# Edge loop: window indices kept across turns on the vector engine, fewer same-engine waits, and reordered tensor and vector work around the logit transpose and the accumulator add

A Trainium2 kernel in raw Bass, reviewed for correctness before it was run.

## The reference

~~~python
import numpy as np
import jax
import jax.numpy as jnp
def _softmax(x, axis=-1):
    return jax.nn.softmax(x, axis=axis)
def _gelu(x):
    return jax.nn.gelu(x, approximate=True)
def _silu(x):
    return jax.nn.silu(x)
def _sigmoid(x):
    return jax.nn.sigmoid(x)
def _layernorm(x, axis=-1, eps=1e-05):
    m = jnp.mean(x, axis=axis, keepdims=True)
    v = jnp.var(x, axis=axis, keepdims=True)
    return (x - m) / jnp.sqrt(v + eps)
def _scatter_add(tgt, idx, src, axis=0):
    return tgt.at[idx].add(src)
def _segment_sum(src, seg, n):
    return jax.ops.segment_sum(src, seg, n)
kernel_name = 'mk_gnn_preln_d1_gnn_r8_a548f8'
def setup_inputs(seed: int=0):
    np.random.seed(seed)
    _w = jnp.asarray
    def _rec_inputs():
        import jax
        import jax.numpy as jnp
        _gk = jax.random.key(seed)
        x = -0.0002117 + 1 * jax.random.normal(jax.random.fold_in(_gk, 1), (6250, 256), jnp.float32)
        _s = jax.random.randint(jax.random.fold_in(_gk, 2), (100000,), 0, 6250, jnp.int32)
        _d = jax.random.randint(jax.random.fold_in(_gk, 3), (100000,), 0, 6250, jnp.int32)
        _loop = jnp.arange(6250, dtype=jnp.int32)
        src = jnp.concatenate([_s, _d, _loop])
        dst = jnp.concatenate([_d, _s, _loop])
        _o = jnp.argsort(dst, stable=True)
        src = src[_o]
        dst = dst[_o]
        edge_attr_32 = jax.random.uniform(jax.random.fold_in(_gk, 12), (206250, 32), jnp.float32, 0.0, 1)
        return (x, src, dst, edge_attr_32)
    x, src, dst, edge_attr_32 = _rec_inputs()
    def _L0_gnn_setup():
        import jax, jax.numpy as jnp
        import numpy as np
        N = 12500
        E = 200000
        D_NODE = 256
        D_MSG = 128
        D_RBF = 32
        H = 8
        D_HEAD = D_MSG // H
        key = jax.random.key(seed)
        ks = jax.random.split(key, 12)
        x = jax.random.normal(ks[0], (N, D_NODE), dtype=jnp.float32)
        rbf = jax.random.uniform(ks[1], (E, D_RBF), dtype=jnp.float32)
        dst = jax.random.randint(ks[2], (E,), 0, N)
        r = jax.random.randint(ks[3], (E,), 1, N)
        src = (dst + r) % N
        edge_index = jnp.stack([src, dst]).astype(jnp.int64)
        batch = jnp.zeros((N,), dtype=jnp.int64)
        s = 0.05
        W_n2m = jax.random.normal(ks[4], (D_MSG, D_NODE), dtype=jnp.float32) * s
        W_r2m = jax.random.normal(ks[5], (D_MSG, D_RBF), dtype=jnp.float32) * s
        Wl = jax.random.normal(ks[6], (D_MSG, D_MSG), dtype=jnp.float32) * s
        bl = jnp.zeros((D_MSG,), dtype=jnp.float32)
        Wr = jax.random.normal(ks[7], (D_MSG, D_MSG), dtype=jnp.float32) * s
        br = jnp.zeros((D_MSG,), dtype=jnp.float32)
        We = jax.random.normal(ks[8], (D_MSG, D_MSG), dtype=jnp.float32) * s
        att = jax.random.normal(ks[9], (H, D_HEAD), dtype=jnp.float32) * s
        bias = jnp.zeros((D_MSG,), dtype=jnp.float32)
        W_m2n = jax.random.normal(ks[10], (D_NODE, D_MSG), dtype=jnp.float32) * s
        return {'x': x, 'rbf': rbf, 'edge_index': edge_index, 'batch': batch, 'W_n2m': W_n2m, 'W_r2m': W_r2m, 'Wl': Wl, 'bl': bl, 'Wr': Wr, 'br': br, 'We': We, 'att': att, 'bias': bias, 'W_m2n': W_m2n}
    _L0_gnn_all = _L0_gnn_setup()
    _L0_gnn_in = {k: v for k, v in _L0_gnn_all.items() if k in ('W_n2m', 'W_r2m', 'Wl', 'bl', 'Wr', 'br', 'We', 'att', 'bias', 'W_m2n')}
    del _L0_gnn_all
    return {'x': x, 'src': src, 'dst': dst, 'edge_attr_32': edge_attr_32, 'L0_gnn_W_n2m': _L0_gnn_in['W_n2m'], 'L0_gnn_W_r2m': _L0_gnn_in['W_r2m'], 'L0_gnn_Wl': _L0_gnn_in['Wl'], 'L0_gnn_bl': _L0_gnn_in['bl'], 'L0_gnn_Wr': _L0_gnn_in['Wr'], 'L0_gnn_br': _L0_gnn_in['br'], 'L0_gnn_We': _L0_gnn_in['We'], 'L0_gnn_att': _L0_gnn_in['att'], 'L0_gnn_bias': _L0_gnn_in['bias'], 'L0_gnn_W_m2n': _L0_gnn_in['W_m2n']}
def reference(x, src, dst, edge_attr_32, L0_gnn_W_n2m, L0_gnn_W_r2m, L0_gnn_Wl, L0_gnn_bl, L0_gnn_Wr, L0_gnn_br, L0_gnn_We, L0_gnn_att, L0_gnn_bias, L0_gnn_W_m2n):
    import jax
    import jax.numpy as jnp
    def _L0_gnn_ref(x, rbf, edge_index, batch, W_n2m, W_r2m, Wl, bl, Wr, br, We, att, bias, W_m2n):
        import jax, jax.numpy as jnp
        import numpy as np
        N = 12500
        E = 200000
        D_NODE = 256
        D_MSG = 128
        D_RBF = 32
        H = 8
        D_HEAD = D_MSG // H
        n = x.shape[0]
        h, d = att.shape
        xm = x @ W_n2m.T
        ea = rbf @ W_r2m.T
        src, dst = (edge_index[0], edge_index[1])
        deg = jax.ops.segment_sum(jnp.ones((ea.shape[0],), ea.dtype), dst, num_segments=n)
        loop_attr = jax.ops.segment_sum(ea, dst, num_segments=n) / jnp.maximum(deg, 1.0)[:, None]
        loop_idx = jnp.arange(n, dtype=src.dtype)
        src_f = jnp.concatenate([src, loop_idx])
        dst_f = jnp.concatenate([dst, loop_idx])
        ea_f = jnp.concatenate([ea, loop_attr], axis=0)
        xl = (xm @ Wl.T + bl).reshape(n, h, d)
        xr = (xm @ Wr.T + br).reshape(n, h, d)
        e = (ea_f @ We.T).reshape(-1, h, d)
        u = jax.nn.leaky_relu(xl[src_f] + xr[dst_f] + e, 0.2)
        logits = jnp.einsum('ehd,hd->eh', u, att)
        mx = jax.ops.segment_max(logits, dst_f, num_segments=n)
        p = jnp.exp(logits - mx[dst_f])
        denom = jax.ops.segment_sum(p, dst_f, num_segments=n)
        alpha = p / denom[dst_f]
        msg = xl[src_f] * alpha[:, :, None]
        out = jax.ops.segment_sum(msg, dst_f, num_segments=n).reshape(n, h * d) + bias
        return out @ W_m2n.T
    edge_index = jnp.stack([src, dst])
    batch0 = jnp.zeros((6250,), jnp.int32)
    h = jnp.maximum(_layernorm(x, axis=-1), 0.0)
    x = x + _L0_gnn_ref(h, edge_attr_32, edge_index, batch0, L0_gnn_W_n2m, L0_gnn_W_r2m, L0_gnn_Wl, L0_gnn_bl, L0_gnn_Wr, L0_gnn_br, L0_gnn_We, L0_gnn_att, L0_gnn_bias, L0_gnn_W_m2n)
    return x
_drawn_inputs = setup_inputs
def setup_inputs(seed=0):
    import zlib
    import numpy as np
    out = dict(_drawn_inputs(seed))
    spreads = {'L0_gnn_bl': (0.0, 0.1), 'L0_gnn_br': (0.0, 0.8), 'L0_gnn_bias': (0.0, 0.1)}
    factors = {'edge_attr_32': 8.0,
     'L0_gnn_W_r2m': 8.0,
     'L0_gnn_Wr': 8.0,
     'L0_gnn_We': 8.0,
     'L0_gnn_att': 8.0}
    for name, (base, spread) in spreads.items():
        noise = np.random.default_rng([zlib.crc32(name.encode()), seed]).standard_normal(out[name].shape)
        drawn = base * np.exp(spread * noise) if base else spread * noise
        out[name] = jnp.asarray(drawn.astype(out[name].dtype))
    for name, factor in factors.items():
        out[name] = (out[name] * factor).astype(out[name].dtype)
    return out
~~~

## The kernel before

This version passed the check below.

Parts that the change does not touch are left out, as marked.

~~~python
from contextlib import ExitStack
import numpy as np
import concourse.bass as bass
from concourse import mybir
FP32, BF16, I32 = mybir.dt.float32, mybir.dt.bfloat16, mybir.dt.int32
ALU, ACT, AX = mybir.AluOpType, mybir.ActivationFunctionType, mybir.AxisListType
P = 128
N, D_NODE, D_MSG, D_RBF, HEADS = 6250, 256, 128, 32, 8
D_HEAD = D_MSG // HEADS
E = 206250
TILES = 4
GROUP = TILES * P
GROUPS = -(-E // GROUP)
OVERLAP = GROUPS * GROUP - E
WINDOWS = -(-N // P)
LAST_ROWS = N - (WINDOWS - 1) * P
STEPS = GROUPS + WINDOWS - 1
CHUNKS = -(-GROUPS // P)
ROW = D_MSG + HEADS
PARTS = 3
HC = D_HEAD + 1
MSG = HEADS * HC
CNT = MSG + 1
AGG = CNT + D_RBF
MAXIMA = TILES * HEADS
FILLED = 72
BIG = 2.0 ** 100
NO_NODE = 1 << 20
X_LIMIT = 60.0
EPS = 1e-5
SLOPE = 0.2
RING = 8
UNROLL = 8
META = 3 * TILES
XCHUNKS = 6
WRING = 4
FB = 7
FBATCH = WINDOWS // FB
# ... lines 39 to 48 left out
def inside(j, count):
    return not isinstance(j, int) or 0 <= j < count
def one(k):
    return slice(k, k + 1) if isinstance(k, int) else bass.DynSlice(k, 1)
def parts_of(parts, w, i):
    return parts[:, one(w), i].rearrange("p a d -> p (a d)")
def settled(eng, value):
    return value if isinstance(value, int) else eng.snap(eng.to_reg(value))
def high(words):
    return words.bitcast(BF16).rearrange("p (c two) -> p c two", two=2)[:, :, 1]
def at(tile, w):
    if isinstance(w, int):
        return tile[:, w]
    return tile[:, bass.DynSlice(w, 1), :].rearrange("p a d -> p (a d)")
def gat_kernel(nc, x, src, dst, edge_attr, W_n2m, W_r2m, Wl, bl, Wr, br, We, att, bias, W_m2n, out):
    xl_table = nc.dram_tensor("xl_table", (WINDOWS * P, ROW), FP32, kind="Internal").ap()
    xr_table = nc.dram_tensor("xr_table", (WINDOWS * P, ROW), FP32, kind="Internal").ap()
    meta_dram = nc.dram_tensor("meta_dram", (GROUPS, P, META), I32, kind="Internal").ap()
    starts_dram = nc.dram_tensor("starts_dram", (GROUPS, TILES, P), FP32, kind="Internal").ap()
    with ExitStack() as ctx:
        def sb(name, shape, dt=FP32):
            return ctx.enter_context(nc.sbuf_tensor(name, shape, dt))
# ... lines 71 to 82 left out
        banks = ctx.enter_context(nc.psum_tensor("banks", [P, 8, 512], FP32))
# ... lines 84 to 94 left out
def prologue(nc, banks, xl_table, meta_dram, starts_dram, inputs,
# ... lines 96 to 101 left out
    with ExitStack() as ctx:
        def sb(name, shape, dt=FP32):
            return ctx.enter_context(nc.sbuf_tensor(name, shape, dt))
        def sem(name):
            return ctx.enter_context(nc.semaphore(name))
# ... lines 107 to 194 left out
        def _(pool):
            nc.gpsimd.memset(ones[:], 1.0).then_inc(ones_ready, 1)
            nc.gpsimd.memset(ident[:], 0.0).then_inc(ident_zero, 1)
            nc.gpsimd.memset(x_sb[:, full_w, :], 0.0).then_inc(x_tail_zero, 1)
            nc.gpsimd.memset(masked[:], NO_NODE).then_inc(mask_ready, 1)
# ... lines 200 to 206 left out
            pool.wait_ge(ident_ready, 1)
            nc.gpsimd.tensor_copy(ident16[:], ident[:]).then_inc(ident16_ready, 1)
        @block.scalar
        def _(act):
# ... lines 211 to 240 left out
            for w, s, _ in sweep(act, -2, WRING, WINDOWS - 2, WINDOWS + 2, WRING):
                if inside(w + 2, WINDOWS):
                    if inside(w, WINDOWS):
                        act.wait_ge(hT_done, w + 1)
                    nc.scalar.activation(h[:, s % 2], at(x_sb, w + 2), ACT.Relu, bias=shift[:, one(w + 2)],
                                         scale=rstd[:, one(w + 2)]).then_inc(h_ready, 1)
                if inside(w - 1, WINDOWS):
                    act.wait_ge(lr_ready, w)
# ... lines 249 to 255 left out
        def _(pe):
# ... lines 257 to 259 left out
            for i in range(3):
                nc.tensor.transpose(wps[0][:, i * P:(i + 1) * P], Wlre[:, i], ident[:]).then_inc(wT_done, 1)
            for i in range(2):
                nc.tensor.transpose(wps[1][:, i * P:(i + 1) * P], Wout[:, i], ident[:]).then_inc(wT_done, 1)
            pe.wait_ge(lasts_ready, 1)
            nc.tensor.matmul(cps[0:WINDOWS, 0:GROUPS], ones[0:1, 0:WINDOWS], lasts[:], start=True, stop=True
# ... lines 266 to 282 left out
            for w, s, _ in sweep(pe, -1, WRING, WINDOWS - 2, WINDOWS, WRING):
                if inside(w + 1, WINDOWS):
# ... lines 285 to 288 left out
                    nc.tensor.transpose(hT_ps[n][:, 0:P], h[:, n, 0:P], ident[:])
                    nc.tensor.transpose(hT_ps[n][:, P:2 * P], h[:, n, P:2 * P], ident[:]).then_inc(hT_done, 1)
                if inside(w, WINDOWS):
                    pe.wait_ge(hT_ready, w + 1)
# ... lines 293 to 299 left out
        def _(dve):
            dve.wait_ge(groups_in, 16 * (2 * CHUNKS + 3))
            for c in range(CHUNKS):
# ... lines 303 to 317 left out
                nc.vector.tensor_scalar(starts_b[0:r, c % 2, :, 1:P].rearrange("g t p -> g p t"), e[:, 0:P - 1, :],
                                        -BIG, None, ALU.mult).then_inc(starts_ready, 1)
                dve.wait_ge(starts_ready, c + 1)
                nc.vector.tensor_scalar(e[:, 0:P - 1, :], e[:, 0:P - 1, :], BIG, None, ALU.mult).then_inc(flags_ready, 1)
            for w in range(WINDOWS):
                if w % xc == 0:
# ... lines 324 to 330 left out
            dve.wait_ge(mv_done, WINDOWS)
            nc.vector.tensor_scalar(var_eps[:], mv[:, :, 1], EPS, None, ALU.add).then_inc(var_done, 1)
            dve.wait_ge(iotas_int, 3)
            nc.vector.tensor_copy(iota_n[:], iota_ni[:]).then_inc(iotas_ready, 1)
            nc.vector.tensor_copy(iota_s[:], iota_si[:]).then_inc(iotas_ready, 1)
            nc.vector.tensor_copy(iota_w[:], iota_wi[:]).then_inc(iotas_ready, 1)
            dve.wait_ge(iotas_ready, 3)
            nc.vector.tensor_scalar(bound_w[:], iota_w[:], float(P), None, ALU.mult).then_inc(iotas_ready, 1)
            dve.wait_ge(lasts_in, 32)
            nc.vector.tensor_copy(lasts[:], lasts_i[:]).then_inc(lasts_ready, 1)
# ... lines 341 to 343 left out
            nc.vector.scalar_tensor_tensor(out=shift[:], in0=mv[:, :, 0], scalar=-1.0, in1=rstd[:],
                                           op0=ALU.mult, op1=ALU.mult).then_inc(shift_done, 1)
            dve.wait_ge(wT_done, 5)
            nc.vector.tensor_copy(WlreT[:].rearrange("p i d -> p (i d)"), wps[0][:, 0:3 * P]).then_inc(wT_ready, 1)
# ... lines 348 to 361 left out
            nc.vector.tensor_tensor(Watt[:], Wall[:, :, 0:D_MSG], att_bc[:].unsqueeze(1).broadcast_to([P, 7, D_MSG]),
                                    ALU.mult).then_inc(w_att, 1)
            dve.wait_ge(w_att, 1)
            nc.vector.tensor_reduce(Wshare[:], Watt[:].rearrange("p b (h d) -> p b h d", h=HEADS), AX.X, ALU.add
                                    ).then_inc(w_sum, 1)
            dve.wait_ge(w_sum, 1)
            nc.vector.tensor_scalar(Wall[:, :, D_MSG:ROW], Wshare[:], SLOPE, None, ALU.mult).then_inc(w_share, 1)
            dve.wait_ge(w_share, 1)
            for t in range(TILES):
# ... lines 371 to 378 left out
            dve.wait_ge(counted, 2)
            nc.vector.tensor_scalar(first[:], count[:], float(GROUPS - 1), None, ALU.min).then_inc(clipped, 1)
            dve.wait_ge(clipped, 1)
            nc.vector.tensor_tensor(first_step[:], first[:], iota_w[0:WINDOWS], ALU.add).then_inc(first_ready, 1)
            dve.wait_ge(first_ready, 1)
            nc.vector.tensor_scalar(begun[:], iota_s[:], first_step[:], None, ALU.is_ge).then_inc(begun_ready, 1)
            dve.wait_ge(walk_spread, 1)
            nc.vector.tensor_scalar(base_tab[:], cps[:, 0:STEPS], -1.0, float(P), ALU.add, ALU.mult).then_inc(tabs_ready, 1)
            nc.vector.tensor_scalar(walk[0:1, 0], cps[0:1, 0:STEPS], -1.0, None, ALU.add).then_inc(walk_done, 1)
            dve.wait_ge(walk_done, 1)
            nc.vector.tensor_copy(win_tab[:], walk[0:1, 0]).then_inc(tabs_ready, 1)
            nc.vector.tensor_tensor(walk[0:1, 1], iota_s[0:1, :], walk[0:1, 0], ALU.subtract).then_inc(grp_done, 1)
            dve.wait_ge(grp_done, 1)
            nc.vector.tensor_copy(grp_tab[:], walk[0:1, 1]).then_inc(tabs_ready, 1)
# ... lines 393 to 397 left out
            for w, s, r in sweep(dve, -1, WRING, WINDOWS - 2, WINDOWS + 2, WRING):
# ... lines 399 to 410 left out
                if inside(w - 1, WINDOWS):
                    dve.wait_ge(hi_ready, w)
                    nc.vector.tensor_tensor(rest[:, (s - 1) % WRING], lr_sb[:, (s - 1) % WRING, ROW:],
                                            parts_of(xr_parts, w - 1, 0), ALU.subtract).then_inc(rest_ready, 1)
                if inside(w - 2, WINDOWS):
                    dve.wait_ge(mid_ready, w - 1)
                    nc.vector.tensor_tensor(parts_of(xr_parts, w - 2, 2), rest[:, (s - 2) % WRING],
                                            parts_of(xr_parts, w - 2, 1), ALU.subtract).then_inc(lo_ready, 1)
def edge_loop(nc, banks, xl_table, meta_dram, starts_dram, edge_attr,
              xr_parts, ident, ident16, iota_n, att_relu, Wc_diag, base_tab, win_tab, grp_tab, edge_tab,
              acc, node_max):
    with ExitStack() as ctx:
        def sb(name, shape, dt=FP32):
            return ctx.enter_context(nc.sbuf_tensor(name, shape, dt))
        def sem(name):
            return ctx.enter_context(nc.semaphore(name))
# ... lines 427 to 455 left out
        rbfT_ps = banks[:, 2, GROUP // 2:GROUP // 2 + P]
        LT_all, LT_ps = banks[0:FILLED, 3, 0:P], banks[0:MAXIMA, 3, 0:P]
        FT_all, FT_ps = banks[:, 4, 0:FILLED], banks[:, 4, 0:MAXIMA].rearrange("p (t h) -> p t h", h=HEADS)
        ext_all, ext_ps = banks[:, 5, 0:MAXIMA], banks[:, 5, 0:MAXIMA].rearrange("p (t h) -> p t h", h=HEADS)
        M_ps = banks[:, 6, 0:MAXIMA].rearrange("p (t h) -> p t h", h=HEADS)
        U_ps = banks[:, 7, 0:AGG]
        loads = [sem(f"loads{i}") for i in range(RING)]
        gathers = [sem(f"gathers{i}") for i in range(RING)]
        FULL, GATHERED = 3 * 16, TILES * 16
        state_ready, ones_set = sem("state_ready"), sem("ones_set")
        (slot_ready, dist_ready, oh_ready, ohT_done, ohT_ready, rbfT_ready, z_done, z_ready, att_done, sum_done,
         logit_ready, LT_done, scan_done, FT_done, last_ready, last_lo_ready, ext_done, step_done, max_ready,
         fall_ready, max_kept, max_lo_ready, M_done, above_done, centred_ready, weight_ready, shrink_ready,
         attr_ready, msg_ready, agg_done, scaled, added) = map(sem, (
             "slot_ready", "dist_ready", "oh_ready", "ohT_done", "ohT_ready", "rbfT_ready", "z_done", "z_ready",
             "att_done", "sum_done", "logit_ready", "LT_done", "scan_done", "FT_done", "last_ready", "last_lo_ready",
             "ext_done", "step_done", "max_ready", "fall_ready", "max_kept", "max_lo_ready", "M_done", "above_done",
             "centred_ready", "weight_ready", "shrink_ready", "attr_ready", "msg_ready", "agg_done", "scaled", "added"))
        block = ctx.enter_context(nc.Block())
        first, last_turn = -3, STEPS + 3
        looped = (RING - 3, STEPS - 3)
        @block.sync
        def _(sp):
            for k, s, _ in sweep(sp, 0, RING, STEPS, STEPS):
                if inside(k - RING, STEPS):
                    sp.wait_ge(agg_done, k - RING + 1)
                g = sp.value_load(grp_tab[0:1, one(k)], min_val=0, max_val=GROUPS - 1)
                e = sp.value_load(edge_tab[0:1, one(k)], min_val=0, max_val=E - GROUP)
                sp.dma_start(meta[:, s], meta_dram[bass.DynSlice(g, 1)].rearrange("g p m -> p (g m)")
                             ).then_inc(loads[s], 16)
                sp.dma_start(rbf[:, s], edge_attr[bass.DynSlice(e, GROUP), :].rearrange("(p t) k -> p (t k)", t=TILES)
                             ).then_inc(loads[s], 16)
                row = starts_dram[bass.DynSlice(g, 1)].rearrange("g t p -> t g p")
                sp.dma_start(starts[:, s], row.broadcast_to([TILES, HEADS, P])).then_inc(loads[s], 16)
        @block.gpsimd
        def _(pool):
            nc.gpsimd.memset(logit_all[:], 1.0).then_inc(state_ready, 1)
            nc.gpsimd.memset(run_all[:], 0.0).then_inc(state_ready, 1)
            nc.gpsimd.memset(minus_big[:], -BIG).then_inc(state_ready, 1)
            for k, s, r in sweep(pool, 0, RING, STEPS, STEPS):
                full = settled(pool, (r + 1) * FULL)
                pool.wait_ge(state_ready, 3)
                pool.wait_ge(loads[s], full)
                for t in range(TILES):
                    pool.indirect_dma_start(out=xl_g[:, s, t], out_offset=None, in_=xl_table,
                                            in_offset=bass.IndirectOffsetOnAxis(ap=meta[:, s, t:t + 1], axis=0)
                                            ).then_inc(gathers[s], 16)
        @block.tensor
        def _(pe):
            for k, s, r in sweep(pe, first, *looped, last_turn):
                if inside(k + 1, STEPS):
                    w = pe.value_load(win_tab[0:1, one(k + 1)], min_val=0, max_val=WINDOWS - 1)
                if inside(k - 3, STEPS):
                    pe.wait_ge(msg_ready, k - 2)
                    pe.wait_ge(attr_ready, k - 2)
                    if inside(k - 4, STEPS):
                        pe.wait_ge(added, k - 3)
                    for t in range(TILES):
                        mm = nc.tensor.matmul(U_ps, onehot[:, (s - 3) % RING, t], msg[:, (s - 3) % 2, t],
                                              start=t == 0, stop=t == TILES - 1)
                    mm.then_inc(agg_done, 1)
                if inside(k - 1, STEPS):
                    pe.wait_ge(scan_done, k)
                    nc.tensor.transpose(FT_all, run_all[:], ident[0:FILLED, 0:FILLED]).then_inc(FT_done, 1)
                if inside(k - 2, STEPS):
                    pe.wait_ge(max_lo_ready, k - 1)
                    for t in range(TILES):
                        to_edges = onehotT[:, (s - 2) % 4, t * P:(t + 1) * P]
                        nc.tensor.matmul(M_ps[:, t], to_edges, high(new_max[:]), start=True, stop=False)
                        mm = nc.tensor.matmul(M_ps[:, t], to_edges, max_lo[:], start=False, stop=True)
                    mm.then_inc(M_done, 1)
                if inside(k + 1, STEPS):
                    pe.wait_ge(rbfT_ready, k + 2)
                    if inside(k, STEPS):
                        pe.wait_ge(z_ready, k + 1)
                    for t in range(0, TILES, 2):
                        nc.tensor.matmul(z_ps[:, t:t + 2, 0:ROW], rbfT[:, (s + 1) % 2],
                                         Wc_diag[:, t * ROW:(t + 2) * ROW], start=True, stop=False)
                if inside(k + 2, STEPS):
                    pe.wait_ge(oh_ready, k + 3)
                    if inside(k + 1, STEPS):
                        pe.wait_ge(rbfT_ready, k + 2)
                    for t in range(TILES):
                        nc.tensor.transpose(ohT_ps[:, t * P:(t + 1) * P], high(onehot[:, (s + 2) % RING, t]), ident16[:])
                    nc.tensor.transpose(rbfT_ps, rbf[:, (s + 2) % RING], ident[:]).then_inc(ohT_done, 1)
                if inside(k - 1, STEPS):
                    pe.wait_ge(last_lo_ready, k)
                    nc.tensor.matmul(ext_all, ident16[:], minus_big[:], start=True, stop=False)
                    for t in range(TILES):
                        to_nodes = high(onehot[:, (s - 1) % RING, t])
                        flag = high(meta[:, (s - 1) % RING, 2 * TILES + t:2 * TILES + t + 1])
                        nc.tensor.matmul(ext_ps[:, t], to_nodes, flag.broadcast_to([P, HEADS]), start=False, stop=False)
                        nc.tensor.matmul(ext_ps[:, t], to_nodes, high(last_max[:, t]), start=False, stop=False)
                        mm = nc.tensor.matmul(ext_ps[:, t], to_nodes, last_lo[:, t], start=False, stop=t == TILES - 1)
                    mm.then_inc(ext_done, 1)
                if inside(k, STEPS):
                    full = settled(pe, k + 1)
                    pe.wait_ge(state_ready, 3)
                    pe.wait_ge(logit_ready, full)
                    nc.tensor.transpose(LT_all, logit_all[:, s % 2], ident[:]).then_inc(LT_done, 1)
                if inside(k + 1, STEPS):
                    pe.wait_ge(ohT_ready, k + 2)
                    for t in range(TILES):
                        for part in range(PARTS):
                            mm = nc.tensor.matmul(z_ps[:, t, 0:ROW], onehotT[:, (s + 1) % 4, t * P:(t + 1) * P],
                                                  parts_of(xr_parts, w, part),
                                                  start=False, stop=t % 2 == 1 and part == PARTS - 1)
                    mm.then_inc(z_done, 1)
        @block.scalar
        def _(act):
            for k, s, r in sweep(act, first, *looped, last_turn):
                if inside(k + 3, STEPS):
                    s3, r3 = (s + 3) % RING, r + (s + 3) // RING
                    act.wait_ge(loads[s3], (r3 + 1) * FULL)
                    nc.scalar.activation(minus_slot[:], meta[:, s3, TILES:2 * TILES].bitcast(FP32), ACT.Identity,
                                         scale=-1.0, bias=base_tab[:, one(k + 3)]).then_inc(slot_ready, 1)
                if inside(k - 2, STEPS):
                    if inside(k - 4, STEPS):
                        act.wait_ge(agg_done, k - 3)
                    nc.scalar.activation(msg[:, s % 2, :, CNT:AGG],
                                         rbf[:, (s - 2) % RING].rearrange("p (t k) -> p t k", t=TILES), ACT.Copy
                                         ).then_inc(attr_ready, 1)
                if inside(k + 3, STEPS):
                    act.wait_ge(slot_ready, k + 4)
                    for t in range(TILES):
                        nc.scalar.activation(distance[:, t], iota_n[:], ACT.Abs, bias=minus_slot[:, t:t + 1]
                                             ).then_inc(dist_ready, 1)
                if inside(k - 2, STEPS):
                    act.wait_ge(fall_ready, k - 1)
                    nc.scalar.activation(shrink[:, s % 2], fall[:, s % 2], ACT.Exp).then_inc(shrink_ready, 1)
                if inside(k + 3, STEPS):
                    act.wait_ge(dist_ready, (k + 4) * TILES)
                    nc.scalar.activation(onehot[:, (s + 3) % RING], distance[:], ACT.Relu, scale=-1.0, bias=1.0
                                         ).then_inc(oh_ready, 1)
                if inside(k - 2, STEPS):
                    act.wait_ge(centred_ready, k - 1)
                    nc.scalar.activation(msg[:, s % 2, :, 0:MSG].rearrange("p t (h c) -> p t h c", c=HC)[:, :, :, D_HEAD],
                                         centred[:], ACT.Exp).then_inc(weight_ready, 1)
                if inside(k + 2, STEPS):
                    act.wait_ge(ohT_done, k + 3)
                    nc.scalar.activation(onehotT[:, (s + 2) % 4], ohT_ps, ACT.Copy).then_inc(ohT_ready, 1)
                    nc.scalar.activation(rbfT[:, s % 2], rbfT_ps, ACT.Copy).then_inc(rbfT_ready, 1)
        @block.vector
        def _(dve):
            nc.vector.memset(acc[:], 0.0).then_inc(scaled, 1)
            nc.vector.memset(node_max[:], -BIG).then_inc(max_kept, 1)
            nc.vector.memset(msg[:, :, :, MSG:CNT], 1.0).then_inc(ones_set, 1)
            dve.wait_ge(state_ready, 3)
            dve.wait_ge(ones_set, 1)
            for k, s, r in sweep(dve, first, *looped, last_turn):
                if inside(k - 2, STEPS):
                    w = dve.value_load(win_tab[0:1, one(k - 2)], min_val=0, max_val=WINDOWS - 1)
                if inside(k, STEPS):
                    dve.wait_ge(z_done, k + 1)
                    dve.wait_ge(gathers[s], (r + 1) * GATHERED)
                    nc.vector.tensor_tensor(z[:, s % 2], z_ps[:, :, 0:ROW], xl_g[:, s], ALU.add).then_inc(z_ready, 1)
                if inside(k - 2, STEPS):
                    dve.wait_ge(max_ready, k - 1)
                    nc.vector.tensor_tensor(max_lo[:], new_max[:], high(new_max[:]), ALU.subtract
                                            ).then_inc(max_lo_ready, 1)
                    nc.vector.tensor_tensor(fall[:, s % 2], at(node_max, w), new_max[:], ALU.subtract
                                            ).then_inc(fall_ready, 1)
                if inside(k - 1, STEPS):
                    dve.wait_ge(LT_done, k)
                    nc.vector.tensor_tensor_scan(run_max, starts[:, (s - 1) % RING], LT_ps, -BIG, ALU.add, ALU.max
                                                 ).then_inc(scan_done, 1)
                if inside(k - 2, STEPS):
                    dve.wait_ge(fall_ready, k - 1)
                    nc.vector.tensor_scalar(at(node_max, w), new_max[:], 1.0, None, ALU.mult).then_inc(max_kept, 1)
                if inside(k, STEPS):
                    dve.wait_ge(z_ready, k + 1)
                    nc.vector.scalar_tensor_tensor(out=u_att[:], in0=z[:, s % 2, :, 0:D_MSG], scalar=0.0,
                                                   in1=att_relu[:].unsqueeze(1).broadcast_to([P, TILES, D_MSG]),
                                                   op0=ALU.max, op1=ALU.mult).then_inc(att_done, 1)
                if inside(k - 1, STEPS):
                    dve.wait_ge(FT_done, k)
                    flags = meta[:, (s - 1) % RING, 2 * TILES:META].bitcast(FP32)
                    nc.vector.scalar_tensor_tensor(out=last_max[:], in0=flags.unsqueeze(2).broadcast_to([P, TILES, HEADS]),
                                                   scalar=1.0 / BIG, in1=FT_ps, op0=ALU.mult, op1=ALU.mult
                                                   ).then_inc(last_ready, 1)
                if inside(k - 2, STEPS):
                    dve.wait_ge(M_done, k - 1)
                    nc.vector.tensor_tensor(above[:], logit[s % 2], M_ps, ALU.subtract).then_inc(above_done, 1)
                if inside(k - 1, STEPS):
                    dve.wait_ge(last_ready, k)
                    nc.vector.tensor_tensor(last_lo[:], last_max[:], high(last_max[:].rearrange("p t h -> p (t h)")
                                            ).rearrange("p (t h) -> p t h", h=HEADS), ALU.subtract
                                            ).then_inc(last_lo_ready, 1)
                if inside(k - 2, STEPS):
                    dve.wait_ge(above_done, k - 1)
                    nc.vector.tensor_scalar(centred[:], above[:], X_LIMIT, None, ALU.min).then_inc(centred_ready, 1)
                if inside(k, STEPS):
                    dve.wait_ge(att_done, k + 1)
                    nc.vector.tensor_reduce(u_sum[:], u_att[:].rearrange("p t (h d) -> p t h d", d=D_HEAD),
                                            AX.X, ALU.add).then_inc(sum_done, 1)
                if inside(k - 1, STEPS):
                    w_max = dve.value_load(win_tab[0:1, one(k - 1)], min_val=0, max_val=WINDOWS - 1)
                if inside(k - 3, STEPS):
                    w_sum = dve.value_load(win_tab[0:1, one(k - 3)], min_val=0, max_val=WINDOWS - 1)
                    dve.wait_ge(shrink_ready, k - 2)
                    if inside(k - 4, STEPS):
                        dve.wait_ge(added, k - 3)
                    a = acc[:, one(w_sum), 0:MSG].rearrange("p a (h c) -> p (a h) c", c=HC)
                    nc.vector.tensor_tensor(a, a, shrink[:, (s - 3) % 2].unsqueeze(2).broadcast_to([P, HEADS, HC]),
                                            ALU.mult).then_inc(scaled, 1)
                if inside(k, STEPS):
                    dve.wait_ge(sum_done, k + 1)
                    nc.vector.tensor_tensor(logit[s % 2], u_sum[:], z[:, s % 2, :, D_MSG:ROW], ALU.add
                                            ).then_inc(logit_ready, 1)
                if inside(k - 1, STEPS):
                    dve.wait_ge(ext_done, k)
                    nc.vector.tensor_reduce(step_max[:], ext_ps.rearrange("p t h -> p h t"), AX.X, ALU.max
                                            ).then_inc(step_done, 1)
                if inside(k - 2, STEPS):
                    dve.wait_ge(weight_ready, k - 1)
                    m = msg[:, s % 2, :, 0:MSG].rearrange("p t (h c) -> p t h c", c=HC)
                    nc.vector.tensor_tensor(m[:, :, :, 0:D_HEAD],
                                            xl_g[:, (s - 2) % RING, :, 0:D_MSG].rearrange("p t (h d) -> p t h d", d=D_HEAD),
                                            m[:, :, :, D_HEAD:HC].broadcast_to([P, TILES, HEADS, D_HEAD]), ALU.mult
                                            ).then_inc(msg_ready, 1)
                if inside(k - 1, STEPS):
                    dve.wait_ge(step_done, k)
                    dve.wait_ge(max_kept, k)
                    nc.vector.tensor_tensor(new_max[:], step_max[:], at(node_max, w_max), ALU.max).then_inc(max_ready, 1)
                if inside(k - 3, STEPS):
                    dve.wait_ge(agg_done, k - 2)
                    dve.wait_ge(scaled, k - 1)
                    nc.vector.tensor_tensor(at(acc, w_sum), at(acc, w_sum), U_ps, ALU.add).then_inc(added, 1)
def finale(nc, banks, x, xl_table, xr_table, ident, att_relu, Wc_diag, W_outT, bias_col, acc, node_max, out):
    with ExitStack() as ctx:
        def sb(name, shape, dt=FP32):
            return ctx.enter_context(nc.sbuf_tensor(name, shape, dt))
        def sem(name):
            return ctx.enter_context(nc.semaphore(name))
        x_in = sb("x_in", [P, 2, FB, D_NODE])
        xl_in = sb("xl_in", [P, 2, FB, ROW])
        xr_in = sb("xr_in", [P, 2, FB, ROW])
        deg = sb("deg", [P, FB])
        inv_deg = sb("inv_deg", [P, FB])
        mean = sb("mean", [P, FB, D_RBF])
        meanT = sb("meanT", [D_RBF, FB, P])
        u_att = sb("u_att_loop", [P, FB, D_MSG])
        u_sum = sb("u_sum_loop", [P, FB, HEADS])
        loop_logit = sb("loop_logit", [P, FB, HEADS])
        top = sb("top", [P, FB, HEADS])
        falls = sb("falls", [P, 2, FB, HEADS])
# ... lines 702 to 721 left out
        T_ps = banks[:, 0:2].rearrange("p b (w d) -> p (b w) d", d=P)
        z_ps = banks[:, 2:6].rearrange("p b (w d) -> p (b w) d", d=256)
        y_ps = banks[:, 6:8].rearrange("p b (w d) -> p (b w) d", d=D_NODE)
        halves = ((0, 4), (4, FB))
        LOADED = 3 * 16
# ... lines 727 to 759 left out
        def _(pe):
            for b, s, r in sweep(pe, *turns):
                n, n_s = b + 1, (s + 1) % 2
                n_r = r + (s + 1) // 2
                if inside(n, FBATCH):
# ... lines 765 to 767 left out
                    for i in range(FB):
                        mm = nc.tensor.transpose(T_ps[0:D_RBF, i], mean[:, i], ident[:])
                    mm.then_inc(meanT_done, 1)
                    pe.wait_ge(loaded[n_s], (n_r + 1) * LOADED)
                    if inside(b, FBATCH):
                        pe.wait_ge(logit_done, n)
                    pe.wait_ge(meanT_ready, n + 1)
                    for i in range(FB):
                        nc.tensor.matmul(z_ps[:, i, 0:ROW], ident[:], xl_in[:, n_s, i], start=True, stop=False)
                        nc.tensor.matmul(z_ps[:, i, 0:ROW], ident[:], xr_in[:, n_s, i], start=False, stop=False)
                        mm = nc.tensor.matmul(z_ps[:, i, 0:ROW], meanT[:, i], Wc_diag[0:D_RBF, 0:ROW],
                                              start=False, stop=True)
                    mm.then_inc(z_done, 1)
                if inside(b, FBATCH):
                    pe.wait_ge(gat_done, b + 1)
                    if isinstance(b, int) and b == FBATCH - 1:
                        pe.wait_ge(tail_loaded, 16)
                    for i in range(FB):
                        mm = nc.tensor.transpose(T_ps[:, i], gat[:, i], ident[:])
                    mm.then_inc(gatT_done, 1)
                    pe.wait_ge(gatT_ready, b + 1)
                    for half, (lo, hi) in enumerate(halves):
                        if half or inside(b - 1, FBATCH):
                            pe.wait_ge(result_ready, b * 2 + half)
                        for i in range(lo, hi):
                            nc.tensor.matmul(y_ps[:, i - lo], gatT[:, i], W_outT[:], start=True, stop=False)
                            mm = nc.tensor.matmul(y_ps[:, i - lo], ident[:], x_in[:, s, i], start=False, stop=True)
                        mm.then_inc(y_done, 1)
        @block.scalar
        def _(act):
            for b, s, r in sweep(act, *turns):
# ... lines 799 to 808 left out
                if inside(b, FBATCH):
                    if inside(b - 2, FBATCH):
                        act.wait_ge(written[s], r * 16)
                    for half, (lo, hi) in enumerate(halves):
                        act.wait_ge(y_done, b * 2 + half + 1)
                        nc.scalar.activation(result[:, s, lo:hi], y_ps[:, 0:hi - lo], ACT.Copy
                                             ).then_inc(result_ready, 1)
        @block.vector
        def _(dve):
# ... lines 818 to 821 left out
            for b, s, r in sweep(dve, *turns):
                n, n_s = b + 1, (s + 1) % 2
                if inside(n, FBATCH):
                    a = span(acc, n)
                    if inside(b, FBATCH):
                        dve.wait_ge(meanT_done, n)
                    nc.vector.tensor_scalar(deg[:], a[:, :, MSG], 1.0, None, ALU.max).then_inc(deg_done, 1)
                    dve.wait_ge(deg_done, n + 1)
                    nc.vector.reciprocal(inv_deg[:], deg[:]).then_inc(inv_done, 1)
# ... lines 831 to 834 left out
                if inside(b, FBATCH):
# ... lines 836 to 841 left out
                    dve.wait_ge(told_done, b + 1)
                    nc.vector.tensor_tensor(total[:], total_old[:], weights[:, 1], ALU.add).then_inc(total_done, 1)
                    nc.vector.tensor_tensor(heads(own[:]), heads(xl_in[:, s, :, 0:D_MSG]), spread(weights[:, 1]),
                                            ALU.mult).then_inc(own_done, 1)
                    dve.wait_ge(total_done, b + 1)
                    nc.vector.reciprocal(inv_total[:], total[:]).then_inc(itotal_done, 1)
                    dve.wait_ge(old_done, b + 1)
                    dve.wait_ge(own_done, b + 1)
                    nc.vector.tensor_tensor(both[:], old[:], own[:], ALU.add).then_inc(both_done, 1)
                    dve.wait_ge(both_done, b + 1)
                    dve.wait_ge(itotal_done, b + 1)
# ... lines 853 to 856 left out
                if inside(n, FBATCH):
                    dve.wait_ge(z_done, n + 1)
                    nc.vector.scalar_tensor_tensor(out=u_att[:], in0=z_ps[:, 0:FB, 0:D_MSG], scalar=0.0,
                                                   in1=att_relu[:].unsqueeze(1).broadcast_to([P, FB, D_MSG]),
                                                   op0=ALU.max, op1=ALU.mult).then_inc(att_done, 1)
                    dve.wait_ge(att_done, n + 1)
                    nc.vector.tensor_reduce(u_sum[:], heads(u_att[:]), AX.X, ALU.add).then_inc(sum_done, 1)
                    dve.wait_ge(sum_done, n + 1)
                    nc.vector.tensor_tensor(loop_logit[:], u_sum[:], z_ps[:, 0:FB, D_MSG:ROW], ALU.add
                                            ).then_inc(logit_done, 1)
                    dve.wait_ge(logit_done, n + 1)
                    nc.vector.tensor_tensor(top[:], loop_logit[:], span(node_max, n), ALU.max).then_inc(top_done, 1)
                    dve.wait_ge(top_done, n + 1)
                    nc.vector.tensor_tensor(falls[:, 0], span(node_max, n), top[:], ALU.subtract
                                            ).then_inc(falls_done, 1)
                    nc.vector.tensor_tensor(falls[:, 1], loop_logit[:], top[:], ALU.subtract).then_inc(falls_done, 1)
_INS = ["x", "src", "dst", "edge_attr_32"] + ["L0_gnn_" + n for n in (
    "W_n2m", "W_r2m", "Wl", "bl", "Wr", "br", "We", "att", "bias", "W_m2n")]
def kernel(**inputs):
# ... lines 876 to 879 left out
    for name in _INS:
        a = np.ascontiguousarray(inputs[name])
        arrays[f"in_{name}"] = a
        args.append(nc.dram_tensor(f"in_{name}", a.shape, mybir.dt.from_np(a.dtype), kind="ExternalInput").ap())
    args.append(nc.dram_tensor("out_0", (N, D_NODE), FP32, kind="ExternalOutput").ap())
# ... lines 885 to 887 left out
~~~

## The change

The change shortens the critical path of one edge-loop turn. The vector engine loads each window index once and keeps it in `window` for the three turns that use it, reloading only at the head of the unrolled body and in unrolled turns. It drops waits on its own work that other waits already imply, and adds `U_ps` into `acc` earlier in the turn. The tensor engine loads its window index later and issues the logit transpose between the two halves of the one-hot z matmuls, so matmul work fills the wait for the logits.

~~~diff
--- before.py
+++ after.py
@@ -502,10 +502,8 @@
                                             ).then_inc(gathers[s], 16)
         @block.tensor
         def _(pe):
             for k, s, r in sweep(pe, first, *looped, last_turn):
-                if inside(k + 1, STEPS):
-                    w = pe.value_load(win_tab[0:1, one(k + 1)], min_val=0, max_val=WINDOWS - 1)
                 if inside(k - 3, STEPS):
                     pe.wait_ge(msg_ready, k - 2)
                     pe.wait_ge(attr_ready, k - 2)
                     if inside(k - 4, STEPS):
@@ -530,8 +528,10 @@
                         pe.wait_ge(z_ready, k + 1)
                     for t in range(0, TILES, 2):
                         nc.tensor.matmul(z_ps[:, t:t + 2, 0:ROW], rbfT[:, (s + 1) % 2],
                                          Wc_diag[:, t * ROW:(t + 2) * ROW], start=True, stop=False)
+                if inside(k + 1, STEPS):
+                    w = pe.value_load(win_tab[0:1, one(k + 1)], min_val=0, max_val=WINDOWS - 1)
                 if inside(k + 2, STEPS):
                     pe.wait_ge(oh_ready, k + 3)
                     if inside(k + 1, STEPS):
                         pe.wait_ge(rbfT_ready, k + 2)
@@ -547,20 +547,23 @@
                         nc.tensor.matmul(ext_ps[:, t], to_nodes, flag.broadcast_to([P, HEADS]), start=False, stop=False)
                         nc.tensor.matmul(ext_ps[:, t], to_nodes, high(last_max[:, t]), start=False, stop=False)
                         mm = nc.tensor.matmul(ext_ps[:, t], to_nodes, last_lo[:, t], start=False, stop=t == TILES - 1)
                     mm.then_inc(ext_done, 1)
-                if inside(k, STEPS):
-                    full = settled(pe, k + 1)
-                    pe.wait_ge(state_ready, 3)
-                    pe.wait_ge(logit_ready, full)
-                    nc.tensor.transpose(LT_all, logit_all[:, s % 2], ident[:]).then_inc(LT_done, 1)
                 if inside(k + 1, STEPS):
                     pe.wait_ge(ohT_ready, k + 2)
-                    for t in range(TILES):
-                        for part in range(PARTS):
-                            mm = nc.tensor.matmul(z_ps[:, t, 0:ROW], onehotT[:, (s + 1) % 4, t * P:(t + 1) * P],
-                                                  parts_of(xr_parts, w, part),
-                                                  start=False, stop=t % 2 == 1 and part == PARTS - 1)
+                for half in (0, 1):
+                    if inside(k + 1, STEPS):
+                        for t in (2 * half, 2 * half + 1):
+                            for part in range(PARTS):
+                                mm = nc.tensor.matmul(z_ps[:, t, 0:ROW], onehotT[:, (s + 1) % 4, t * P:(t + 1) * P],
+                                                      parts_of(xr_parts, w, part),
+                                                      start=False, stop=t % 2 == 1 and part == PARTS - 1)
+                    if half == 0 and inside(k, STEPS):
+                        full = settled(pe, k + 1)
+                        pe.wait_ge(state_ready, 3)
+                        pe.wait_ge(logit_ready, full)
+                        nc.tensor.transpose(LT_all, logit_all[:, s % 2], ident[:]).then_inc(LT_done, 1)
+                if inside(k + 1, STEPS):
                     mm.then_inc(z_done, 1)
         @block.scalar
         def _(act):
             for k, s, r in sweep(act, first, *looped, last_turn):
@@ -601,28 +604,31 @@
             nc.vector.memset(node_max[:], -BIG).then_inc(max_kept, 1)
             nc.vector.memset(msg[:, :, :, MSG:CNT], 1.0).then_inc(ones_set, 1)
             dve.wait_ge(state_ready, 3)
             dve.wait_ge(ones_set, 1)
+            window = {}
             for k, s, r in sweep(dve, first, *looped, last_turn):
-                if inside(k - 2, STEPS):
-                    w = dve.value_load(win_tab[0:1, one(k - 2)], min_val=0, max_val=WINDOWS - 1)
+                for back in (3, 2) if isinstance(k, int) or s == looped[0] % RING else ():
+                    if inside(k - back, STEPS):
+                        window[(s - back) % RING] = dve.value_load(win_tab[0:1, one(k - back)], min_val=0, max_val=WINDOWS - 1)
                 if inside(k, STEPS):
                     dve.wait_ge(z_done, k + 1)
                     dve.wait_ge(gathers[s], (r + 1) * GATHERED)
                     nc.vector.tensor_tensor(z[:, s % 2], z_ps[:, :, 0:ROW], xl_g[:, s], ALU.add).then_inc(z_ready, 1)
                 if inside(k - 2, STEPS):
                     dve.wait_ge(max_ready, k - 1)
                     nc.vector.tensor_tensor(max_lo[:], new_max[:], high(new_max[:]), ALU.subtract
                                             ).then_inc(max_lo_ready, 1)
-                    nc.vector.tensor_tensor(fall[:, s % 2], at(node_max, w), new_max[:], ALU.subtract
+                    w_max = window[(s - 2) % RING]
+                    nc.vector.tensor_tensor(fall[:, s % 2], at(node_max, w_max), new_max[:], ALU.subtract
                                             ).then_inc(fall_ready, 1)
                 if inside(k - 1, STEPS):
                     dve.wait_ge(LT_done, k)
                     nc.vector.tensor_tensor_scan(run_max, starts[:, (s - 1) % RING], LT_ps, -BIG, ALU.add, ALU.max
                                                  ).then_inc(scan_done, 1)
                 if inside(k - 2, STEPS):
                     dve.wait_ge(fall_ready, k - 1)
-                    nc.vector.tensor_scalar(at(node_max, w), new_max[:], 1.0, None, ALU.mult).then_inc(max_kept, 1)
+                    nc.vector.tensor_scalar(at(node_max, w_max), new_max[:], 1.0, None, ALU.mult).then_inc(max_kept, 1)
                 if inside(k, STEPS):
                     dve.wait_ge(z_ready, k + 1)
                     nc.vector.scalar_tensor_tensor(out=u_att[:], in0=z[:, s % 2, :, 0:D_MSG], scalar=0.0,
                                                    in1=att_relu[:].unsqueeze(1).broadcast_to([P, TILES, D_MSG]),
@@ -648,13 +654,13 @@
                     dve.wait_ge(att_done, k + 1)
                     nc.vector.tensor_reduce(u_sum[:], u_att[:].rearrange("p t (h d) -> p t h d", d=D_HEAD),
                                             AX.X, ALU.add).then_inc(sum_done, 1)
                 if inside(k - 1, STEPS):
-                    w_max = dve.value_load(win_tab[0:1, one(k - 1)], min_val=0, max_val=WINDOWS - 1)
+                    window[(s - 1) % RING] = dve.value_load(win_tab[0:1, one(k - 1)], min_val=0, max_val=WINDOWS - 1)
                 if inside(k - 3, STEPS):
-                    w_sum = dve.value_load(win_tab[0:1, one(k - 3)], min_val=0, max_val=WINDOWS - 1)
+                    w_sum = window[(s - 3) % RING]
                     dve.wait_ge(shrink_ready, k - 2)
-                    if inside(k - 4, STEPS):
+                    if not inside(k - 1, STEPS):
                         dve.wait_ge(added, k - 3)
                     a = acc[:, one(w_sum), 0:MSG].rearrange("p a (h c) -> p (a h) c", c=HC)
                     nc.vector.tensor_tensor(a, a, shrink[:, (s - 3) % 2].unsqueeze(2).broadcast_to([P, HEADS, HC]),
                                             ALU.mult).then_inc(scaled, 1)
@@ -665,8 +671,12 @@
                 if inside(k - 1, STEPS):
                     dve.wait_ge(ext_done, k)
                     nc.vector.tensor_reduce(step_max[:], ext_ps.rearrange("p t h -> p h t"), AX.X, ALU.max
                                             ).then_inc(step_done, 1)
+                if inside(k - 3, STEPS):
+                    dve.wait_ge(scaled, k - 1)
+                    dve.wait_ge(agg_done, k - 2)
+                    nc.vector.tensor_tensor(at(acc, w_sum), at(acc, w_sum), U_ps, ALU.add).then_inc(added, 1)
                 if inside(k - 2, STEPS):
                     dve.wait_ge(weight_ready, k - 1)
                     m = msg[:, s % 2, :, 0:MSG].rearrange("p t (h c) -> p t h c", c=HC)
                     nc.vector.tensor_tensor(m[:, :, :, 0:D_HEAD],
@@ -674,14 +684,9 @@
                                             m[:, :, :, D_HEAD:HC].broadcast_to([P, TILES, HEADS, D_HEAD]), ALU.mult
                                             ).then_inc(msg_ready, 1)
                 if inside(k - 1, STEPS):
                     dve.wait_ge(step_done, k)
-                    dve.wait_ge(max_kept, k)
-                    nc.vector.tensor_tensor(new_max[:], step_max[:], at(node_max, w_max), ALU.max).then_inc(max_ready, 1)
-                if inside(k - 3, STEPS):
-                    dve.wait_ge(agg_done, k - 2)
-                    dve.wait_ge(scaled, k - 1)
-                    nc.vector.tensor_tensor(at(acc, w_sum), at(acc, w_sum), U_ps, ALU.add).then_inc(added, 1)
+                    nc.vector.tensor_tensor(new_max[:], step_max[:], at(node_max, window[(s - 1) % RING]), ALU.max).then_inc(max_ready, 1)
 def finale(nc, banks, x, xl_table, xr_table, ident, att_relu, Wc_diag, W_outT, bias_col, acc, node_max, out):
     with ExitStack() as ctx:
         def sb(name, shape, dt=FP32):
             return ctx.enter_context(nc.sbuf_tensor(name, shape, dt))
~~~

## The check

The check is the build for the chip, then a run in the instruction-level simulator with its race detector on. The run must end, and the outputs must be finite and agree with the reference within bounds. The ways it can end:

A. it passes
B. a data race: two accesses to the same memory (SBUF, PSUM or DRAM) that nothing orders, a PSUM bank conflict among them
C. a semaphore race: a wait that different increments can meet, or an increment or clear that is not ordered with a wait and can change what the wait sees
D. deadlock or hang: instructions wait on each other for ever, whether the build finds the cycle, the simulator stops, or the run times out
E. NaN or inf turns up in an output or on the way
F. wrong values: finite, but they differ from the reference by more than the check allows
G. a read of memory that was never written or still holds another tile's data, or an access out of bounds
H. the build refuses the kernel: no space, an operand or instruction that the hardware rules do not allow, or a check of the builder such as low-precision accumulation
I. the chip stops the program with an error

## The review, before the run

**Window indices.** STEPS = 403 + 48 = 451 and `looped` = (5, 448), so a loop body runs slots s = 5, 6, 7, 0, …, 4.
- At s = 5 the `back` loop fills `window[2]` and `window[3]`, and the turn itself fills `window[4]`.
- At s = 6 the reads are `window[4]` (filled at s = 5) and `window[3]` (filled at the head). At s = 7 they are `window[5]` and `window[4]`. Every later read is of an entry filled one or two turns earlier in the same body.
- Nothing crosses the back edge or leaks out of the loop, because integer turns reload both entries. At k = 453 only `back` = 3 loads, and only `w_sum` is used.
- The body makes 10 loads instead of 24. Live ranges are longer, but only a few indices are needed at once.

**`max_kept` wait removed (least trusted place).** In turn k the vector engine writes `at(node_max, w_max)` from `new_max`. Later in the turn it reads `node_max` and overwrites `new_max`. This is a RAW and a WAR hazard on one engine, and no wait on `max_kept` remains.
- What is left is `dve.wait_ge(step_done, k)`. Its producer is a later vector instruction than the `node_max` write, so the order holds if an engine's increments imply that its earlier instructions finished.
- The passing version already depends on that. The transposes into `ohT_ps` wait for `rbfT_ready`, although the earlier ScalarE read of `ohT_ps` signals `ohT_ready`.
- On the vector engine, the `acc` memset signals `scaled`, yet the first scale at k = 3 runs before any wait on `scaled`. Only the wait on the later `ones_set` memset orders them.
- The `step_done` wait is present in every turn that computes `new_max`, including k = 1.

**`added` wait narrowed.** The scale in turn k must follow the add of turn k-1, when `added` reaches k-3.
- TensorE waits for `added` ≥ k-3 before the U matmuls and only then issues the FT transpose. The vector engine waits for `FT_done` ≥ k before the scale.
- That chain exists when `inside(k - 1, STEPS)`. For k = 452 and 453 the explicit waits for 449 and 450 remain. At k = 3 there is no earlier add.

**Accumulator add moved up.** `scaled` starts at 1 from the memset, and the scale in turn k brings it to k-1, which is the value awaited. `agg_done` ≥ k-2 comes from the first work of TensorE's turn k, which needs `msg_ready` k-2 from vector turn k-1. The message multiply of turn k is not needed, so there is no cycle. `U_ps` reuse is still held by TensorE's `added` wait.

**Logit transpose moved.**
- It now follows `ohT_ready` ≥ k+2, produced in ScalarE turn k-1. TensorE had already waited in this turn for the later `rbfT_ready` ≥ k+2, so no new dependency appears.
- The logits of step k need `z_done` k+1 from TensorE turn k-1, plus FT and M, which TensorE issues earlier in turn k. No deadlock.
- `LT_all` is in bank 3, apart from the open z groups. Its previous reader, the scan, is covered by `scan_done` ≥ k before FT.
- The first half closes at t = 1 and the second at t = 3. The `z_ready` wait before `start=True` still protects the old z.
- At k = -1 both halves run without LT; at k = 450 only LT runs. `mm` is the last z matmul whenever `z_done` is incremented, because LT does not assign it.

**Other checks.**
- `w` on TensorE is still loaded before its only use.
- Unwaited `max_kept` increments do no harm; the last one was unwaited before too.
- `new_max` is overwritten only after `M_done` k-1, so TensorE's reads are finished.
- Shapes, dtypes, arithmetic and the order of updates to `acc` and `node_max` are unchanged, so the values should not change.

Chances: A 87%, B 6%, C 1%, D 2%, E 0.5%, F 1%, G 0.5%, H 1.5%, I 0.5%.

Forecast: A

## The result

The version passed the check.

## An earlier try

An earlier version of this change failed with a data race:

~~~text
RaceCondition: Single-core race (core 0)
READ(acc) without proper synchronization with prior op WRITE(acc) which is DVE instruction #8023, but this READ is only synchronized with DVE instructions through #8022.
Prior Instruction I-5608 : DVE TensorTensor out=[dt.float32@acc_set:R[DVE_tmp_5613][[8281, 128], [1, 136]]] in=[dt.float32@acc_set:R[DVE_tmp_5613][[8281, 128], [1, 136]], dt.float32@shrink_set+8:[[16, 128], [1, 8], [0, 17]]] op=AluOpType.mult  update:S[scaled]++1
Current Instruction I-5618 : DVE TensorTensor wait:S[agg_done]>=450 out=[dt.float32@acc_set:R[DVE_tmp_5613][[8281, 128], [1, 169]]] in=[dt.float32@acc_set:R[DVE_tmp_5613][[8281, 128], [1, 169]], dt.float32@banks_set+3584:[[4096, 128], [1, 169]]] op=AluOpType.add  update:S[added]++1
~~~

From that version to this one:

~~~diff
--- before.py
+++ after.py
@@ -653,42 +653,45 @@
                 if inside(k, STEPS):
                     dve.wait_ge(att_done, k + 1)
                     nc.vector.tensor_reduce(u_sum[:], u_att[:].rearrange("p t (h d) -> p t h d", d=D_HEAD),
                                             AX.X, ALU.add).then_inc(sum_done, 1)
                 if inside(k - 1, STEPS):
                     window[(s - 1) % RING] = dve.value_load(win_tab[0:1, one(k - 1)], min_val=0, max_val=WINDOWS - 1)
                 if inside(k - 3, STEPS):
                     w_sum = window[(s - 3) % RING]
                     dve.wait_ge(shrink_ready, k - 2)
+                    if not inside(k - 1, STEPS):
+                        dve.wait_ge(added, k - 3)
                     a = acc[:, one(w_sum), 0:MSG].rearrange("p a (h c) -> p (a h) c", c=HC)
                     nc.vector.tensor_tensor(a, a, shrink[:, (s - 3) % 2].unsqueeze(2).broadcast_to([P, HEADS, HC]),
                                             ALU.mult).then_inc(scaled, 1)
                 if inside(k, STEPS):
                     dve.wait_ge(sum_done, k + 1)
                     nc.vector.tensor_tensor(logit[s % 2], u_sum[:], z[:, s % 2, :, D_MSG:ROW], ALU.add
                                             ).then_inc(logit_ready, 1)
                 if inside(k - 1, STEPS):
                     dve.wait_ge(ext_done, k)
                     nc.vector.tensor_reduce(step_max[:], ext_ps.rearrange("p t h -> p h t"), AX.X, ALU.max
                                             ).then_inc(step_done, 1)
+                if inside(k - 3, STEPS):
+                    dve.wait_ge(scaled, k - 1)
+                    dve.wait_ge(agg_done, k - 2)
+                    nc.vector.tensor_tensor(at(acc, w_sum), at(acc, w_sum), U_ps, ALU.add).then_inc(added, 1)
                 if inside(k - 2, STEPS):
                     dve.wait_ge(weight_ready, k - 1)
                     m = msg[:, s % 2, :, 0:MSG].rearrange("p t (h c) -> p t h c", c=HC)
                     nc.vector.tensor_tensor(m[:, :, :, 0:D_HEAD],
                                             xl_g[:, (s - 2) % RING, :, 0:D_MSG].rearrange("p t (h d) -> p t h d", d=D_HEAD),
                                             m[:, :, :, D_HEAD:HC].broadcast_to([P, TILES, HEADS, D_HEAD]), ALU.mult
                                             ).then_inc(msg_ready, 1)
                 if inside(k - 1, STEPS):
                     dve.wait_ge(step_done, k)
                     nc.vector.tensor_tensor(new_max[:], step_max[:], at(node_max, window[(s - 1) % RING]), ALU.max).then_inc(max_ready, 1)
-                if inside(k - 3, STEPS):
-                    dve.wait_ge(agg_done, k - 2)
-                    nc.vector.tensor_tensor(at(acc, w_sum), at(acc, w_sum), U_ps, ALU.add).then_inc(added, 1)
 def finale(nc, banks, x, xl_table, xr_table, ident, att_relu, Wc_diag, W_outT, bias_col, acc, node_max, out):
     with ExitStack() as ctx:
         def sb(name, shape, dt=FP32):
             return ctx.enter_context(nc.sbuf_tensor(name, shape, dt))
         def sem(name):
             return ctx.enter_context(nc.semaphore(name))
         x_in = sb("x_in", [P, 2, FB, D_NODE])
         xl_in = sb("xl_in", [P, 2, FB, ROW])
         xr_in = sb("xr_in", [P, 2, FB, ROW])
~~~

## Why

**The scale and the add on `acc`.** This is the place an earlier try decided. That try had the add at the end of the turn, with only `dve.wait_ge(agg_done, k - 2)` in front. The race report names the scale (`update:S[scaled]++1`) as writer and the add with `wait:S[agg_done]>=450` as reader. Since k - 2 = 450, this is turn k = 452.

In a turn with `inside(k - 1, STEPS)`, that add stood behind `dve.wait_ge(step_done, k)`. The `step_done` reduce is issued after the scale, so waiting for it covered the scale as well. STEPS is 451, so k = 452 has no k - 1 work, and that cover vanishes. The only wait between scale and add on the vector engine, besides `agg_done`, is `weight_ready`. It goes back through ScalarE to `centred`, the vector instruction just before the scale. That fits the report's "through #8022" against "#8023".

The passing version has `dve.wait_ge(scaled, k - 1)` in every turn that adds. The memset gives 1, and the scale of turn 3 makes it 2 = k - 1, so the value is exact from the first add to the last. The line is needed in full turns too, because the add now stands before the `step_done` wait. `sum_done` and `ext_done` both go back to work before the scale. Moving the add without this wait would leave the pair unordered in every full turn (not run).

**The add of turn k - 1 and the scale of turn k.** `if not inside(k - 1, STEPS): dve.wait_ge(added, k - 3)` keeps the wait in turns 452 and 453. In turns 4 to 451 TensorE waits for `added` before its U matmuls and then issues the FT transpose; turn 3 has no earlier add. The vector engine waits for `FT_done` before it scales.

In turn 452 the `fall_ready` wait is met by an instruction issued after the previous add, so that turn has other cover. Turn 453 has no k - 2 work. Its remaining wait before the scale, `shrink_ready`, goes back to `fall` of turn 452, which precedes that turn's add. Without the guard turn 453 would have nothing (not run).

**`node_max` without the `max_kept` wait.** The write to `at(node_max, w_max)` and the final `new_max` update are in one turn, with the `step_max` reduce between them. `dve.wait_ge(step_done, k)` stands directly before the update in every turn that has it. The race detector counts a wait as cover for all vector instructions up to the signalling one, as its wording "through #8022" says, and the pass agrees.

**Window indices.** The `back` loop reloads both older entries at `s == looped[0] % RING` and in integer turns. Without the reload at the head, the first two turns of the loop body would in every pass use values loaded before the loop. Those fit the first pass only; later passes could address a wrong window, which a race detector need not report (not run).

**Logit transpose between the halves.** `logit_ready` k + 1 needs `z_done` k + 1, which TensorE turn k - 1 gives. FT, M and ext are issued earlier in turn k than the transpose, so no cycle arises. The transpose is not assigned to `mm`, so `z_done` stays on the last z matmul.

**Not settled.** The body of `sweep` and the definition of `z_ps` are left out. No run isolates the `added` guard, the window reload or the `max_kept` removal.

## On a chip

The ordering now rests in places on a later vector instruction's increment covering an earlier one's write, as with `step_done` for `node_max`. The Trainium skill's page "VectorE: DVE Perf Modes" reports stale reads between consecutive vector instructions and says that a semaphore or one intervening vector op removed them, which supports this pattern but does not measure this kernel. Nothing shown says whether the reordering is faster on the chip.

## The review in hindsight

The forecast was right. The step that decided it was counting `scaled`: "`scaled` starts at 1 from the memset, and the scale in turn k brings it to k-1, which is the value awaited." The earlier try lacked exactly that wait. Treating turns 452 and 453 separately for `added` was also right, since turn 453 has no other wait that covers the add before it; the failure of the earlier try in turn 452 was of the other pair, the scale and the add that follows it.

The review gave its least trust to the `max_kept` removal, where cover exists in every turn that needs it. The drain turns of the `acc` chain were the more fragile place, and the review did not say what would happen there without the `scaled` wait.

One statement is too strong: "Only the wait on the later `ones_set` memset orders them." By turn 3 other waits, such as `z_ready`, also sit behind later vector instructions.

## What to carry to other kernels

When a same-engine wait is dropped because another wait implies it, find which later instruction gives the implied order, and check that this instruction exists in every turn. In a software pipeline the fill and drain turns skip stages, so count them one by one: the earlier try failed in turn 452 of the drain. When an instruction is moved, list again which waits now stand between it and its predecessor.
